# A change to a kernel

A Trainium2 kernel in raw Bass. Each change is traced through the code before it is run; then its result is given, and at the end why.

## The inputs

From the reference program:

~~~python
kernel_name = 'mk_decoder_preln_d2_seqx_r4_066f32'
~~~

The reference program's inputs, by name, type and shape:

~~~text
x: float32 [2, 512, 256]
ctx_1024: float32 [2, 1024, 256]
mask_Bx1x1xS2_if1: int32 [2, 1, 1, 1024]
L0_attn_norm_w: float32 [256]
L0_attn_r_w1: float32 [32, 256]
L0_attn_r_b1: float32 [32]
L0_attn_r_w2: float32 [3, 32]
L0_attn_r_b2: float32 [3]
L0_attn_in_proj_w: float32 [1160, 256]
L0_attn_conv_w: float32 [640, 4]
L0_attn_conv_b: float32 [640]
L0_attn_dt_bias: float32 [8]
L0_attn_A_log: float32 [8]
L0_attn_D_param: float32 [8]
L0_attn_gnorm_w: float32 [512]
L0_attn_out_proj_w: float32 [256, 512]
L0_xattn_wq: float32 [256, 256]
L0_xattn_bq: float32 [256]
L0_xattn_wk: float32 [256, 256]
L0_xattn_bk: float32 [256]
L0_xattn_wv: float32 [256, 256]
L0_xattn_bv: float32 [256]
L0_xattn_wo: float32 [256, 256]
L0_xattn_bo: float32 [256]
L0_ffn_w_router: float32 [256, 8]
L0_ffn_b_router: float32 [8]
L0_ffn_w1: float32 [8, 256, 512]
L0_ffn_b1: float32 [8, 512]
L0_ffn_w2: float32 [8, 512, 256]
L0_ffn_b2: float32 [8, 256]
L1_attn_proj_q: float32 [8, 256, 128]
L1_attn_proj_k: float32 [256, 128]
L1_attn_proj_v: float32 [256, 128]
L1_attn_proj_o: float32 [8, 256, 128]
L1_xattn_Wq: float32 [256, 256]
L1_xattn_Wkv: float32 [32, 256]
L1_xattn_Wc: float32 [256, 256]
L1_ffn_Wr: float32 [8, 256]
L1_ffn_W1: float32 [8, 256, 1024]
L1_ffn_b1: float32 [8, 1024]
L1_ffn_Wo: float32 [1024, 256]
L1_ffn_bo: float32 [256]
L1_ffn_gamma: float32 [256]
L1_ffn_beta: float32 [256]
~~~

## The kernel

This version passes the check below. Parts that the changes do not touch are left out, as marked.

~~~python
from contextlib import ExitStack
import concourse.bass as bass
from concourse import mybir
ALU = mybir.AluOpType
ACT = mybir.ActivationFunctionType
AX = mybir.AxisListType
F32 = mybir.dt.float32
BF16 = mybir.dt.bfloat16
I32 = mybir.dt.int32
U32 = mybir.dt.uint32
U16 = mybir.dt.uint16
P = 128
B, S, D = 2, 512, 256
T = B * S
NT = T // P
TB = S // P
AREA = 16384
# ... lines 18 to 23 stand in the diff
    def link(self, ins):
        self.n += 1
        ins.then_inc(self.sem, 1)
        self.eng.wait_ge(self.sem, self.n)
# ... lines 28 to 37 left out
def normalise_vector(dve, src, dst, mv, rstd, rstd_ready, normed, first=0):
# ... lines 39 to 47 left out
        tiles = slice(b * TB, (b + 1) * TB)
# ... lines 49 to 53 left out
class NextStatistics:
    LN_EPS = 1e-05
    def __init__(self, sh, sem):
        self.sh = sh
        self.st6_ready, self.var_ready, self.eps_added, self.rstd_ready = (
            sem("next_" + n) for n in ("st6_ready", "var_ready", "eps_added", "rstd_ready"))
# ... lines 60 to 67 left out
    def gpsimd(self, pool, batches=range(B)):
# ... lines 69 to 78 stand in the diff
                last = pe.transpose(PS[:, KD * b + k, i * P:(i + 1) * P],
                                    XN[:, b * TB + i, k * P:(k + 1) * P], ident[:, :])
            last.then_inc(done, 1)
def spare_matmuls(pe, sh, bank, n):
    for i in range(n):
        pe.matmul(sh.PS[:, bank, :], sh.identb[:, :], sh.identb[:, :].unsqueeze(1).to_broadcast([P, TB, P]), start=True,
                  stop=True, skip_group_check=True)
class Shared:
    pass
class Area:
    def __init__(self, whole):
        self.whole, self.used = whole, 0
    def take(self, shape, dt=F32):
        words = 1
        for n in shape[1:]:
            words *= n
        words = words * mybir.dt.size(dt) // 4
        flat = self.whole[0:shape[0], self.used:self.used + words]
        self.used += words
        if dt != F32:
            flat = flat.bitcast(dt)
        names = "abcd"[:len(shape) - 1]
        return flat.rearrange(f"p ({' '.join(names)}) -> p {' '.join(names)}", **dict(zip(names, shape[1:])))
class ExpertWeights:
    EXP = 8
    def __init__(self, nc, ctx, sh, A, layer):
        self.first = layer == 0
        self.pre = "e_" if self.first else "g_"
        self.F = 512 if self.first else 1024
        self.KF = self.F // P
        area = Area(sh.area)
        self.W1 = area.take([P, KD, self.EXP * self.F])
        self.W2 = area.take([P, self.KF, self.EXP * D]) if self.first else None
        self.A = A
        self.loaded = ctx.enter_context(nc.semaphore(self.pre + "weights_loaded"))
        self.loads = (2 if self.first else 1) * self.EXP
# ... lines 115 to 123 left out
class StageSemaphores:
    def __init__(self, nc):
        self.nc, self.held = nc, []
    def enter_context(self, semaphore):
        handle = semaphore.__enter__()
        self.held.append((semaphore, handle))
        return handle
    def clear(self):
        nums = sorted(h.num for _, h in self.held)
        starts = [n for n in nums if n - 1 not in nums]
        ends = [n + 1 for n in nums if n + 1 not in nums]
        for lo, hi in zip(starts, ends):
            self.nc.all_engine_barrier(sems_to_clear=range(lo, hi))
        self.release()
    def release(self):
        for semaphore, _ in self.held:
            semaphore.__exit__(None, None, None)
def mamba_stage(nc, ctx, sh, A):
    HEADS, HD, DI, DS, TAPS = 8, 64, 512, 64, 4
# ... lines 143 to 149 left out
    PS, X, XN, XT, ident, identb = sh.PS, sh.X, sh.XN, sh.XT, sh.ident, sh.identb
    stage = ExitStack()
    mhalf = sh.mhalf
    def sb(name, shape, dt=F32):
        return stage.enter_context(nc.sbuf_tensor("m_" + name, shape, dt))
    def sem(name):
        return ctx.enter_context(nc.semaphore("m_" + name))
    area, early = Area(sh.area), Area(sh.early)
    XC = [early.take([P, B, PAD + S]) for n in range(2)]
    CV = [early.take([P, B, S]) for n in range(2)]
    w_in = early.take([P, KD, 2 * DI + 2 * DS + HEADS])
# ... lines 161 to 168 left out
    tri, ones = sb("tri", [P, P]), sb("ones", [P, P])
# ... lines 170 to 178 left out
    lg, mxl, pr, psm = sb("lg", [P, B, 3]), sb("mxl", [P, B]), sb("pr", [P, B, 3]), sb("psm", [P, B])
    pmam = sb("pmam", [P, B])
    dtf, dtb = sb("dtf", [HEADS, T]), sb("dtb", [HEADS, 1])
    ab, sp, dt, dA, La, R1, wend, expLa, dec, dw = (
        sb(n, [P, NT, HEADS]) for n in ("ab", "sp", "dt", "dA", "La", "R1", "wend", "expLa", "dec", "dw"))
# ... lines 184 to 195 left out
    small_in, w_in_in, w_out_in, sel_in = (sem(n) for n in ("small_in", "w_in_in", "w_out_in", "sel_in"))
    set_done, var_ready, eps_added, rstd_ready, normed = (
        sem(n) for n in ("set_done", "var_ready", "eps_added", "rstd_ready", "normed"))
    xT_done, xT_ready, masks_made = sem("xT_done"), sem("xT_ready"), sem("masks_made")
    hid_mm, hid_ready, hidB_ready, lg_mm, lg_ready, pr_exp, pr_ready = (
        sem(n) for n in ("hid_mm", "hid_ready", "hidB_ready", "lg_mm", "lg_ready", "pr_exp", "pr_ready"))
    dt_mm, dt_taken, dtT_mm, sp_ready, negA_ready, dA_ready = (
        sem(n) for n in ("dt_mm", "dt_taken", "dtT_mm", "sp_ready", "negA_ready", "dA_ready"))
    nwc_in, dev_ready = sem("nwc_in"), sem("dev_ready")
    la_mm, wend_ready, ltok_ready, lp_mm, lp_ready, dl_ready, dec_ready, dw_ready, dr_ready = (
        sem(n) for n in ("la_mm", "wend_ready", "ltok_ready", "lp_mm", "lp_ready", "dl_ready", "dec_ready",
                         "dw_ready", "dr_ready"))
    proj_done, proj_taken, conv_ready, silu_ready = (
        sem(n) for n in ("proj_done", "proj_taken", "conv_ready", "silu_ready"))
    bg_mm, bg_ready = sem("bg_mm"), sem("bg_ready")
    xh_mm, xd_ready, xt_copied, xds_ready, xhd_ready = (
        sem(n) for n in ("xh_mm", "xd_ready", "xt_copied", "xds_ready", "xhd_ready"))
    d_mm, e_ready, w_ready, y_mm, y_ready, yg_ready = (
        sem(n) for n in ("d_mm", "e_ready", "w_ready", "y_mm", "y_ready", "yg_ready"))
    i_mm, t1_ready, t1_sum, st_mm, sd_ready, st_ready = (
        sem(n) for n in ("i_mm", "t1_ready", "t1_sum", "st_mm", "sd_ready", "st_ready"))
    sq_ready, ms_ready, rms_ready, rr_ready = (sem(n) for n in ("sq_ready", "ms_ready", "rms_ready", "rr_ready"))
    ygT_mm, ygT_ready, out_mm, out_taken = (sem(n) for n in ("ygT_mm", "ygT_ready", "out_mm", "out_taken"))
# ... lines 219 to 504 left out
            def take(n):
                what, _, m = convs[n]
                w = cwbc[:, TAPS - 1:TAPS] if what == "bc" else cwx[:, m, TAPS - 1:TAPS]
                for b in range(B):
                    j = 2 * n + b
                    act.wait_ge(proj_done, j + 1)
                    src = PS[:, 4 + j % 4, :]
                    if b == 0 and n >= 2:
                        act.wait_ge(conv_ready, n - 1)
                    if j == 0:
                        act.wait_ge(set_done, 1)
                    act.activation(XC[n % 2][:, b, PAD:PAD + S], src, ACT.Copy)
                    if n >= 2:
                        act.wait_ge(silu_ready, n - 1)
                    act.activation(CV[n % 2][:, b, :], src, ACT.Identity, scale=w).then_inc(proj_taken, 1)
# ... lines 520 to 767 left out
HEADS, HD = 16, 16
GH = 4
NG = HEADS // GH
UNITS = B * NG
VW = HD + 1
MW = 32
# ... lines 774 to 779 left out
class Attention:
    def __init__(self, nc, ctx, stage, PS, name, NK, KH, ident, identb, loads, NQ=3, NKB=3):
        def sb(n, shape, dt=F32):
            return stage.enter_context(nc.sbuf_tensor(name + n, shape, dt))
        def sem(n):
            return ctx.enter_context(nc.semaphore(name + n))
        self.PS, self.ident, self.identb, self.loads = PS, ident, identb, loads
# ... lines 787 to 790 left out
        self.E = [sb(f"E{n}", [P, GH, S]) for n in range(2)]
        self.mx = sb("mx", [P, TB, GH, 2])
        self.m = sb("m", [P, TB, GH])
# ... lines 794 to 800 stand in the diff
            sem(n) for n in ("s_done", "max_done", "m_ready", "mT_done", "q_ready",
                             "st_done", "exp_done", "av_done", "o_copied", "oT_done", "o_normed", "rc_ready"))
# ... lines 803 to 814 left out
    def tensor(self, pe, between=None, meanwhile=None, prologue=None, during=None, before_maxima=None):
        PS, KT, C = self.PS, self.KT, self.C
# ... lines 817 to 867 left out
        def step(u):
            for kt in range(KT):
# ... lines 870 to 886 left out
                if u == UNITS - 1:
                    meanwhile(pe, kt, KT)
# ... lines 889 to 896 stand in the diff
        for u in range(UNITS):
            step(u)
        values(UNITS - 1, KT - 1)
# ... lines 900 to 904 left out
    def vector(self, dve, between=None, meanwhile=None, prologue=None, during=None):
        PS, C, KT = self.PS, self.C, self.KT
# ... lines 907 to 935 left out
        def normalise(u):
            src = PS[:, 7, :].rearrange("p (t j c) -> p t j c", t=TB, j=GH)
# ... lines 938 to 947 stand in the diff
# ... lines 948 to 971 left out
    def scalar(self, act, during=None):
        PS, KT = self.PS, self.KT
# ... lines 974 to 1001 left out
        for u in range(UNITS):
# ... lines 1003 to 1019 stand in the diff
            for qt in range(TB):
                last = pe.transpose(self.sh.PS[:, k, qt * P:(qt + 1) * P],
                                    self.sh.XN[:, b * TB + qt, k * P:(k + 1) * P], self.sh.ident[:, :])
            last.then_inc(self.oT_done, 1)
# ... lines 1024 to 1038 left out
                self.project(pe, range(n * TB // 2, (n + 1) * TB // 2))
# ... lines 1040 to 1054 stand in the diff
            dve.wait_ge(self.following.rstd_ready, 1)
            for i in range(TB):
                dve.tensor_scalar(sh.XN[:, i, :], sh.X[:, i, :], sh.mv[:, i, 0:1], sh.rstd[:, i:i + 1],
                                  ALU.subtract, ALU.mult).then_inc(self.first_normed, 1)
        for i in range(b * TB, (b + 1) * TB):
            dve.wait_ge(self.out_mm, i + 1)
            dve.tensor_tensor(sh.X[:, i, :], sh.X[:, i, :], sh.PS[:, self.bank(i), 0:D],
                              ALU.add).then_inc(self.out_taken, 1)
# ... lines 1063 to 1068 stand in the diff
        self.xn_ready, self.xT_done, self.xT_ready = (
            ctx.enter_context(nc.semaphore(name + n)) for n in ("xn_ready", "xT_done", "xT_ready"))
# ... lines 1071 to 1073 left out
    def stored(self, eng, b):
        if b >= self.first:
            eng.wait_ge(self.xn_ready, b + 1 - self.first)
    def tensor(self, pe):
# ... lines 1078 to 1086 stand in the diff
    RING = (6, 5, 3, 4, 7)
    FIRST = 2
    def __init__(self, nc, ctx, sh, A):
        def sem(n):
            return ctx.enter_context(nc.semaphore("keys_" + n))
        early = Area(sh.early)
        self.PS, self.A = sh.PS, A
        self.ctxT = early.take([P, KD, B * self.NK])
        self.wq, self.wk, self.wv = (early.take([P, KD, D]) for _ in range(3))
        early.used = 2 * (B * (3 + S) + B * S) + KD * 1160
        self.mask = early.take([P, B, self.NK])
        self.bq, self.bk = early.take([P, KD]), early.take([P, KD])
        self.ktc = early.take([TAIL_ROWS, 2])
        self.maski = self.mask.bitcast(I32)
        self.mask_in, self.wk_in, self.rest_in = sem("mask_in"), sem("wk_in"), sem("rest_in")
        self.ctx_in = [sem(f"ctx_in{b}") for b in range(B)]
        self.mm, self.masked = sem("mm"), sem("masked")
    def load(self, sp):
        A, NK = self.A, self.NK
# ... lines 1106 to 1128 left out
def cross_stage(nc, ctx, sh, A):
    NK = 1024
    PS, X, XN, XT, keys = sh.PS, sh.X, sh.XN, sh.XT, sh.keys
    stage = ExitStack()
    def sb(name, shape, dt=F32):
        return stage.enter_context(nc.sbuf_tensor("c_" + name, shape, dt))
    def sem(name):
        return ctx.enter_context(nc.semaphore("c_" + name))
    area = Area(sh.area)
    KT = NK // P
    wo, bo = sb("wo", [P, KD, D]), sb("bo", [P, D])
    VB = sb("VB", [P, UNITS, KT, GH, VW])
    loads = 1 + sum(map(len, KEY_SLOTS)) + 1 + sum(map(len, QUERY_SLOTS))
    at = Attention(nc, ctx, stage, PS, "c_a", NK, GH, sh.ident, sh.identb, loads)
    at.V = VB
# ... lines 1144 to 1146 left out
    KP = [area.take([P, B, KD, NK], BF16) for _ in range(3)]
    QP = [area.take([P, KD, T], BF16) for _ in range(3)]
    F, R = ([area.take([P, BANK]) for _ in range(4)] for _ in "FR")
    FK = [at.E[1][:, n, :] for n in range(2)]
# ... lines 1151 to 1156 stand in the diff
    p0_ready, p1_ready, p2_ready, r_ready = sem("p0_ready"), sem("p1_ready"), sem("p2_ready"), sem("r_ready")
    far_r_ready, far_p2_ready, xb_ready = sem("far_r_ready"), sem("far_p2_ready"), sem("xb_ready")
# ... lines 1159 to 1181 left out
    def value_rows(t):
        b, kt = divmod(t, KT)
        return VB[:, b * NG:(b + 1) * NG, kt, :, 0:HD]
    def spread_heads(src):
        return src.rearrange("p (g h c) -> p g h c", g=NG, h=GH)
# ... lines 1187 to 1193 stand in the diff
            def tails(u):
                sp.dma_start(at.Qs[u % 3][TAIL:ROWS, :, :].rearrange("r h n -> r (h n)").bitcast(U16),
                             A["q_tail"]).then_inc(at.loaded[u % 3], 16)
                sp.wait_ge(tails_set, u // NG + 1)
                sp.dma_start(at.Ks[u % 3][TAIL:ROWS, :, :], ktail[:, u // NG, :].unsqueeze(1)
                             .to_broadcast([TAIL_ROWS, GH, NK])).then_inc(at.loaded[u % 3], 16)
            def key_part(u, p):
                b, g = divmod(u, NG)
                src = KP[p][g % 2 * 64:g % 2 * 64 + 64, b, g // 2, :]
                for slot in KEY_SLOTS[p]:
                    sp.dma_start(at.Ks[u % 3][slot * HD:(slot + 1) * HD, :, :], src).then_inc(at.loaded[u % 3], 16)
            def query_part(u, p):
                b, g = divmod(u, NG)
                src = QP[p][g % 2 * 64:g % 2 * 64 + 64, g // 2, b * S:(b + 1) * S]
# ... lines 1208 to 1223 left out
            sp.dma_start(wo[:, :, :], A["c_wo"]).then_inc(wo_in, 16)
            sp.dma_start(bo[:, :], A["c_bo"]).then_inc(wo_in, 16)
            sp.dma_start(bvc[:, :, :], A["c_bv"]).then_inc(wo_in, 16)
# ... lines 1227 to 1232 stand in the diff
        @block.gpsimd
        def _(pool):
            pool.memset(VB[:, :, :, :, HD:VW], 1.0).then_inc(v_ones, 1)
# ... lines 1236 to 1290 left out
            def prologue(dve, c):
                for n in {0: (5,), 2: (6,), 3: (7,)}.get(c, ()):
                    take_far_keys(n)
# ... lines 1294 to 1296 left out
        def _(act):
# ... lines 1298 to 1368 left out
            act.activation(bvo[:, :], bank("bo", 0)[:, 0:D], ACT.Copy).then_inc(a_taken, 1)
            def late_values(act, u, kt):
                if kt == 4 and u < UNITS // B:
# ... lines 1372 to 1377 stand in the diff
                pe.wait_ge(xn_ready, b + 1)
                for k in range(KD):
                    j = KD * b + k
                    if j >= 3:
                        pe.wait_ge(xT_ready, j - 2)
# ... lines 1383 to 1404 left out
            def make_values(t, dst):
                for k in range(KD):
                    last = pe.matmul(dst, ctxT[:, k, t * P:(t + 1) * P], wv[:, k, :], start=(k == 0), stop=(k == KD - 1),
                                     skip_group_check=True)
# ... lines 1409 to 1412 left out
            pe.wait_ge(keys.rest_in, 80)
            make_queries(0)
            transposes(1)
            make_keys(4)
# ... lines 1417 to 1423 stand in the diff
                    make_keys(5 + c)
                if 4 <= c < 8:
                    for t in range(2 * (c - 4), 2 * (c - 3)):
                        make_values(t, ring("v", t)[:, 0:D])
                if c == 8:
                    dst = ring("bo", 0)
                    pe.wait_ge(wo_in, 48)
                    for k in range(KD):
                        last = pe.matmul(dst[:, 0:D], bvc[:, k, :], wo[:, k, :], start=(k == 0), stop=(k == KD - 1))
                    last.then_inc(bo_mm, 1)
# ... lines 1434 to 1465 left out
    PS, X, XN, XT = sh.PS, sh.X, sh.XN, sh.XT
    stage = ExitStack()
    def sb(name, shape, dt=F32):
        return stage.enter_context(nc.sbuf_tensor("s_" + name, shape, dt))
    def sem(name):
        return ctx.enter_context(nc.semaphore("s_" + name))
    queries = sh.queries = FirstQueries(nc, sh.held, sem, sh, A)
    nm = Norm(nc, ctx, sh, "s_n")
    nm.xn_loaded = sh.xn_back
    following = NextStatistics(sh, sem)
    wq, wo = sb("wq", [P, H, KD, DK]), sb("wo", [P, H, D])
# ... lines 1477 to 1485 left out
    wq_in, wo_in = sem("wq_in"), sem("wo_in")
# ... lines 1487 to 1489 left out
        sem(n) for n in ("s_mm", "mx_ready", "nmx_ready", "p_ready", "rs_ready", "pn_ready", "t_mm", "pt_ready"))
# ... lines 1491 to 1674 left out
    def __init__(self, nc, ctx, A):
        def sb(n, shape):
            return ctx.enter_context(nc.sbuf_tensor("ctx_" + n, shape, F32))
        NK = A["h_ctxT"].shape[2]
        self.NKT = NK // P
        self.ctxT = sb("T", [P, KD, NK])
        self.w = sb("w", [P, KD, 2 * HD])
        self.kv = sb("kv", [P, self.NKT, 2 * HD])
        self.rows = nc.dram_tensor("ctx_rows", [NK, 2 * HD], F32, kind="Internal").ap()
        self.loaded, self.mm, self.ready, self.stored = (
            ctx.enter_context(nc.semaphore("ctx_" + n)) for n in ("loaded", "mm", "ready", "stored"))
        self.A = A
# ... lines 1687 to 1703 left out
    def __init__(self, nc, ctx, sem, sh, A):
        self.w = ctx.enter_context(nc.sbuf_tensor("hq_w", [P, KD, D], F32))
        self.QF = ctx.enter_context(nc.sbuf_tensor("hq_QF", [P, KD, T], F32))
        self.sh, self.A = sh, A
        self.w_in, self.normed, self.xT_done, self.xT_ready, self.mm, self.ready = (
            sem("hq_" + n) for n in ("w_in", "normed", "xT_done", "xT_ready", "mm", "ready"))
# ... lines 1710 to 1712 left out
        sh = self.sh
# ... lines 1714 to 1719 left out
        PS = self.sh.PS
# ... lines 1721 to 1732 left out
    def scalar(self, act):
        for k in range(KD):
            act.wait_ge(self.xT_done, k + 1)
            act.activation(self.sh.XT[:, k, 0:S], self.sh.PS[:, k, :], ACT.Copy).then_inc(self.xT_ready, 1)
        for m in range(KD):
            act.wait_ge(self.mm, m + 1)
            act.activation(self.QF[:, m, 0:S], self.sh.PS[:, 2 + m, :], ACT.Copy).then_inc(self.ready, 1)
def hard_cross_stage(nc, ctx, sh, A):
    NK = 1024
    PS, X, XN, XT = sh.PS, sh.X, sh.XN, sh.XT
    stage = ExitStack()
    def sb(name, shape, dt=F32):
        return stage.enter_context(nc.sbuf_tensor("h_" + name, shape, dt))
    def sem(name):
        return ctx.enter_context(nc.semaphore("h_" + name))
    wq, QF = sh.queries.w, sh.queries.QF
    wc = sb("wc", [P, KD, D])
# ... lines 1750 to 1752 left out
    at = Attention(nc, ctx, stage, PS, "h_a", S, 1, sh.ident, sh.identb, loads, NQ, B)
    at.V, at.value_unit, at.key_buffer = V, lambda u: u // NG, lambda u: u // NG
# ... lines 1755 to 1763 left out
    wc_in = sem("wc_in")
    xn_ready, xT_done, xT_ready = sem("xn_ready"), sem("xT_done"), sem("xT_ready")
# ... lines 1766 to 1770 left out
        sem(n) for n in ("ends_set", "ks_own", "ks_ready", "kT_mm", "k_ready", "v_ready"))
# ... lines 1772 to 1778 stand in the diff
# ... lines 1779 to 1784 left out
    with stage, nc.Block() as block:
# ... lines 1786 to 1791 stand in the diff
            def query_part(u, p):
                b, g = divmod(u, NG)
                src = QP[p][g % 2 * 64:g % 2 * 64 + 64, g // 2, b * S:(b + 1) * S]
                for slot in QUERY_SLOTS[p]:
                    sp.dma_start(at.Qs[u % NQ][slot * HD:(slot + 1) * HD, :, :], src).then_inc(at.loaded[u % NQ], 16)
# ... lines 1797 to 1871 left out
            def prologue(dve, c):
                if c < TB - 1:
                    best(TB + 1 + c)
# ... lines 1875 to 1880 left out
        def _(act):
# ... lines 1882 to 1913 left out
            def during(act, u, kt):
                if (u, kt) == (0, 2):
# ... lines 1916 to 1921 stand in the diff
                pe.wait_ge(xn_ready, TB)
                for k in range(KD):
# ... lines 1924 to 1926 left out
                    last.then_inc(xT_done, 1)
# ... lines 1928 to 1957 left out
# ... lines 1958 to 1966 stand in the diff
                if (u, kt) == (0, 1):
                    pe.wait_ge(at.q_ready, GH // 2)
                    pe.wait_ge(at.q_upper_ready, GH // 2)
# ... lines 1970 to 1982 left out
    def __init__(self, nc, ctx, stage, PS, pre, bank):
        def sb(n, shape, dt=F32):
            return stage.enter_context(nc.sbuf_tensor(pre + n, shape, dt))
        def sem(n):
            return ctx.enter_context(nc.semaphore(pre + n))
        W = self.W
        self.bank = PS[:, bank, :]
        self.const = sb("const", [P, 3 * W + 2 * P + 2 * NT + 1])
        c = Area(self.const)
        self.tri, self.iota_m = c.take([P, P]), c.take([P, P])
        self.iota, self.iotaP, self.trash = c.take([P, W]), c.take([P, W]), c.take([P, W])
        self.reverse, self.next_tile, self.rowid = c.take([P, NT]), c.take([P, NT]), c.take([P, 1])
        self.ge, self.TH = sb("ge", [P, NT, W]), sb("TH", [P, NT, W])
        self.tile1, self.r = sb("tile1", [P, NT]), sb("r", [P, NT])
        self.R = sb("R", [P, NT, P], BF16)
        self.V = sb("V", [P, NT, 2, W], BF16)
        self.d, self.src = sb("d", [P, W]), sb("src", [P, W], U32)
        self.V_ready, self.R_ready, self.mm, self.src_ready = (sem(n) for n in ("V_ready", "R_ready", "mm", "src_ready"))
# ... lines 2001 to 2006 left out
        c.link(dve.scalar_tensor_tensor(out=self.r[:, :], in0=self.tile1[:, :], scalar=-float(P), in1=slotf[:, :],
                                        op0=ALU.mult, op1=ALU.add))
# ... lines 2009 to 2029 left out
        c.link(dve.scalar_tensor_tensor(out=self.d[:, :], in0=self.bank[:, W:2 * W], scalar=float(P), in1=self.d[:, :],
                                        op0=ALU.mult, op1=ALU.add))
        dve.tensor_scalar(self.src[:, :], self.d[:, :], -float(P), 0.0, ALU.add, ALU.max).then_inc(self.src_ready, 1)
def experts0_stage(nc, ctx, sh, A):
    sh.context = Context(nc, sh.held, A)
    sh.wk, sh.wv = (sh.held.enter_context(nc.sbuf_tensor("s_" + n, [P, KD, P], F32)) for n in ("wk", "wv"))
    weights = sh.weights[0]
    EXP, F, KF = weights.EXP, weights.F, weights.KF
    TILES = SLOT_TILES
    RING = 3
    PS, X, XN, XT = sh.PS, sh.X, sh.XN, sh.XT
    stage = ExitStack()
    def sb(name, shape, dt=F32):
        return stage.enter_context(nc.sbuf_tensor("e_" + name, shape, dt))
    def sem(name):
        return ctx.enter_context(nc.semaphore("e_" + name))
# ... lines 2046 to 2054 stand in the diff
    lg, ex = sb("lg", [P, NT, EXP]), sb("ex", [P, NT, EXP])
    top, first_of = sb("top", [P, NT]), sb("first_of", [P, NT])
    hit = sb("hit", [P, NT, EXP])
    OHb = sb("OHb", [P, NT, EXP], BF16)
# ... lines 2059 to 2062 left out
    count = sb("count", [P, EXP])
    cmp_ = sb("cmp", [P, EXP, EXP])
    tiles, upto, base = sb("tiles", [P, EXP]), sb("upto", [P, EXP]), sb("base", [P, EXP])
# ... lines 2066 to 2075 left out
    Zs = [sb(f"Z{n}", [P, 2 * D]) for n in range(RING)]
# ... lines 2077 to 2084 stand in the diff
        sem(n) for n in ("rows_stored", "dest_ready", "vp_ready", "prob_mm", "prob_ready"))
    xsT_mm, xsT_ready, w1_mm, h_sum, hT_mm, hT_ready, w2_mm = (
        sem(n) for n in ("xsT_mm", "xsT_ready", "w1_mm", "h_sum", "hT_mm", "hT_ready", "w2_mm"))
    xb_ready, z_ready, st_ready, var_ready, eps_added, rstd_ready, out_ready = (
        sem(n) for n in ("xb_ready", "z_ready", "st_ready", "var_ready", "eps_added", "rstd_ready", "out_ready"))
# ... lines 2090 to 2096 left out
        return slice(half * D, (half + 1) * D)
# ... lines 2098 to 2104 stand in the diff
            for b in range(B):
                i = slice(b * TB, (b + 1) * TB)
                nm.stored(sp, b)
                sp.dma_start(whole[:, i, rows_of(0)], XN[:, i, :]).then_inc(rows_stored, 16)
            sp.dma_start(B1[:, :], A["e_b1"].to_broadcast([P, EXP * F])).then_inc(b_in, 16)
            sp.dma_start(B2[:, :], A["e_b2"]).then_inc(b_in, 16)
# ... lines 2111 to 2157 left out
        def _(dve):
# ... lines 2159 to 2169 stand in the diff
            turn = inv.reverse.unsqueeze(1).to_broadcast(wide)
            c.link(dve.tensor_tensor(hit[:, :, :], lg[:, :, :], best, ALU.is_ge))
            c.link(dve.tensor_tensor(hit[:, :, :], hit[:, :, :], turn, ALU.mult))
            c.link(dve.tensor_reduce(first_of[:, :], hit[:, :, :], AX.X, ALU.max))
            dve.tensor_tensor(OHb[:, :, :], turn, first_of[:, :].unsqueeze(2).to_broadcast(wide),
# ... lines 2175 to 2181 stand in the diff
            dve.wait_ge(ones_set, 2)
            c.link(dve.tensor_tensor_scan(upto[:, :], one8[:, :], tiles[:, :], 0.0, ALU.mult, ALU.add))
            c.link(dve.tensor_tensor(base[:, :], upto[:, :], tiles[:, :], ALU.subtract))
# ... lines 2185 to 2273 left out
                    take_x(t + 2)
# ... lines 2275 to 2287 stand in the diff
            hot = OHb[:, :, :].rearrange("p i e -> p (i e)")
            pe.matmul(PS[:, 5, 0:NT * EXP], trib[:, :], hot, start=True, stop=False, skip_group_check=True)
            for i in range(1, NT):
# ... lines 2291 to 2297 stand in the diff
                pe.wait_ge(vp_ready, 3)
# ... lines 2299 to 2350 left out
def experts1_stage(nc, ctx, sh, A):
    sh.held.close()
    weights = sh.weights[1]
    EXP, F, KF = weights.EXP, weights.F, weights.KF
# ... lines 2355 to 2358 left out
    PS, X, XN, XT = sh.PS, sh.X, sh.XN, sh.XT
    SR = sh.XX[:, :].rearrange("p (t c) -> p t c", t=NT)
    stage = ExitStack()
    def sb(name, shape, dt=F32):
        return stage.enter_context(nc.sbuf_tensor("g_" + name, shape, dt))
    def sem(name):
# ... lines 2365 to 2371 stand in the diff
    trib, ones = sb("trib", [P, P], BF16), sb("ones", [P, P], BF16)
# ... lines 2373 to 2375 left out
    lg = sb("lg", [P, NT, EXP])
    top, first_of = sb("top", [P, NT]), sb("first_of", [P, NT])
    hit = sb("hit", [P, NT, EXP])
    OHb = sb("OHb", [P, NT, EXP], BF16)
    count, upto, base = sb("count", [P, EXP]), sb("upto", [P, EXP]), sb("base", [P, EXP])
# ... lines 2381 to 2396 left out
    Yo = [sb(f"Yo{n}", [P, D]) for n in range(2)]
# ... lines 2398 to 2405 stand in the diff
        sem(n) for n in ("xn_stored", "rows_stored", "pair_src_ready", "ids_ready"))
# ... lines 2407 to 2409 left out
        sem(n) for n in ("xsT_mm", "xsT_ready", "w1_mm", "h_sum", "h_ready", "h_added"))
# ... lines 2411 to 2416 left out
        return 7 if t < NT - 1 else 0
# ... lines 2418 to 2424 stand in the diff
                i = slice(b * TB, (b + 1) * TB)
                nm.stored(sp, b)
                sp.dma_start(xn_rows.rearrange("(t p) c -> p t c", p=P)[:, i, :], XN[:, i, :]).then_inc(xn_stored, 16)
            sp.dma_start(B1[:, :], A["g_b1"].to_broadcast([P, EXP * F])).then_inc(b1_in, 16)
            whole = rows.rearrange("(t p) c -> p t c", p=P)
# ... lines 2430 to 2436 left out
        def _(pool):
# ... lines 2438 to 2441 left out
            def gather(p):
                if p >= RING:
                    pool.wait_ge(xsT_mm, p - RING + 1)
                src = inv.src if p == 0 else pair_src
# ... lines 2446 to 2454 left out
            def add_rest(t):
                pool.wait_ge(rest_gathered[t % 4], 16 * (t // 4 + 1))
                pool.tensor_tensor(SR[:, t, 0:D], SR[:, t, 0:D], B2[:, :], ALU.add).then_inc(rest_ready, 1)
# ... lines 2458 to 2464 stand in the diff
                if t == 0:
# ... lines 2466 to 2491 left out
        def _(dve):
# ... lines 2493 to 2495 left out
            dve.wait_ge(const_in, 16)
# ... lines 2497 to 2503 stand in the diff
            c.link(dve.tensor_tensor(hit[:, :, :], hit[:, :, :], turns, ALU.mult))
            c.link(dve.tensor_reduce(first_of[:, :], hit[:, :, :], AX.X, ALU.max))
            dve.tensor_tensor(OHb[:, :, :], turns, first_of[:, :].unsqueeze(2).to_broadcast(wide),
# ... lines 2507 to 2513 stand in the diff
# ... lines 2514 to 2637 left out
# ... lines 2638 to 2650 stand in the diff
            hot = OHb[:, :, :].rearrange("p i e -> p (i e)")
            pe.matmul(PS[:, 5, 0:NT * EXP], trib[:, :], hot, start=True, stop=False, skip_group_check=True)
            for i in range(1, NT):
# ... lines 2654 to 2660 stand in the diff
# ... lines 2661 to 2724 left out
    A = {}
# ... lines 2726 to 2757 left out
        A[n] = dim_major(A[n])
# ... lines 2759 to 2766 left out
    A["e_small"] = np.concatenate([ktile(I["L0_ffn_w_router"]).reshape(P, -1), rows(I["L0_ffn_b_router"])], axis=1)
# ... lines 2768 to 2775 left out
    A["g_wr"] = ktile(I["L1_ffn_Wr"].T)
# ... lines 2777 to 2792 left out
    sh.const_in = ctx.enter_context(nc.semaphore("const_in"))
    sh.x_in = [ctx.enter_context(nc.semaphore(f"x_in{b}")) for b in range(B)]
# ... lines 2795 to 2805 left out
def decoder(nc, A, out, stages=None):
    ctx = ExitStack()
    with ctx:
        sh = Shared()
        sh.PS = ctx.enter_context(nc.psum_tensor("PS", [P, 8, BANK], F32))
        sh.XX = ctx.enter_context(nc.sbuf_tensor("X", [P, 2 * NT * D], F32))
        sh.X, sh.XN = (sh.XX[:, h * NT * D:(h + 1) * NT * D].rearrange("p (t c) -> p t c", t=NT) for h in range(2))
        sh.XT = ctx.enter_context(nc.sbuf_tensor("XT", [P, KD, T], F32))
# ... lines 2814 to 2816 left out
        sh.ident = ctx.enter_context(nc.sbuf_tensor("ident", [P, P], F32))
        sh.identb = ctx.enter_context(nc.sbuf_tensor("identb", [P, P], BF16))
        sh.area = ctx.enter_context(nc.sbuf_tensor("area", [P, AREA], F32))
# ... lines 2820 to 2822 left out
# ... lines 2823 to 2840 stand in the diff
# ... lines 2841 to 2851 left out
~~~

## The check

Each version is built for the chip and then run in the instruction-level simulator with its race detector on. The run must end, and the outputs must be finite and agree with the reference within bounds. A version can fail by a data race, a semaphore race, a deadlock, NaN or inf, wrong values, a read of memory that it has not written, or a refusal by the build. The simulator fills memory that was never written with NaN and refuses most reads of bytes that still belong to an earlier tile.

## Change 1, to the kernel above

~~~diff
--- before.py
+++ after.py
@@ -18,6 +18,7 @@
 EARLY = 8488
 KD = D // P
 BANK = 512
+ROUTER_BANK, EXPERTS = 6, 8
 class Chain:
     def __init__(self, eng, sem):
         self.eng, self.sem, self.n = eng, sem, 0
@@ -69,10 +70,10 @@
         inverse_deviations_gpsimd(pool, self.sh.mhalf, self.sh.mv, self.sh.rstd, self.LN_EPS,
                                   self.var_ready, self.eps_added, self.rstd_ready, batches)
 def transposes_tensor(pe, PS, XN, ident, ready, per_batch, done, loaded=None, first=0):
-    for b in range(B):
+    for b in range(first, B):
         if loaded is not None:
             pe.wait_ge(loaded[b], 16)
-        elif b >= first:
+        else:
             pe.wait_ge(ready, (b + 1 - first) * per_batch)
         for k in range(KD):
             for i in range(TB):
@@ -794,7 +795,6 @@
         self.MT = sb("MT", [P, TB, GH, MW], BF16)
         self.Oraw = sb("Oraw", [P, S])
         self.rc = sb("rc", [P, TB, GH])
-        self.Otok = sb("Otok", [P, UNITS, TB, GH * HD])
         self.loaded = [sem(f"loaded{n}") for n in range(NQ)]
         (self.s_done, self.max_done, self.m_ready, self.mT_done, self.q_ready,
          self.st_done, self.exp_done, self.av_done, self.o_copied, self.oT_done, self.o_normed, self.rc_ready) = (
@@ -889,8 +889,8 @@
         for c in range(C + 1):
             for j in range(GH):
                 scores(c // C, c % C, j)
-            if prologue:
-                prologue(pe, c)
+                if prologue:
+                    prologue(pe, c, j)
         if between:
             between()
         maxima_transposes(0)
@@ -938,10 +938,11 @@
             dve.wait_ge(self.oT_done, u + 1)
             dve.reciprocal(self.rc[:, :, :], src[:, :, :, HD]).then_inc(self.rc_ready, 1)
             dve.wait_ge(self.rc_ready, u + 1)
+            b, g = divmod(u, NG)
+            self.wait_rows_read(dve, b)
             dve.tensor_tensor(
-                self.Otok[:, u, :, :].rearrange("p t (j c) -> p (t j) c", j=GH),
-                PS[:, 7, :].rearrange("p (t c) -> p t c", c=MW)[:, :, 0:HD],
-                self.rc[:, :, :].rearrange("p t j -> p (t j)").unsqueeze(2).to_broadcast([P, TB * GH, HD]),
+                self.XN[:, b * TB:(b + 1) * TB, g * GH * HD:(g + 1) * GH * HD].rearrange("p t (j c) -> p t j c", j=GH),
+                src[:, :, :, 0:HD], self.rc[:, :, :].unsqueeze(3).to_broadcast([P, TB, GH, HD]),
                 ALU.mult).then_inc(self.o_normed, 1)
         def step(u):
             for kt in range(KT):
@@ -1003,17 +1004,19 @@
             step(u)
         copy_output(UNITS - 1)
 class OutputProjection:
-    def __init__(self, at, sh, sem, w, w_in, w_loads, biased=None):
+    def __init__(self, at, sh, sem, w, w_in, w_loads, router, router_in, biased=None):
         self.biased = biased
+        self.router, self.router_in = router, router_in
         self.following = NextStatistics(sh, sem)
         self.at, self.sh, self.w, self.w_in, self.w_loads = at, sh, w, w_in, w_loads
-        self.o_placed, self.oT_done, self.oT_ready, self.out_mm, self.out_taken, self.first_normed = (
-            sem("po_" + n) for n in ("o_placed", "oT_done", "oT_ready", "out_mm", "out_taken", "first_normed"))
+        self.oT_done, self.oT_ready, self.out_mm, self.out_taken, self.first_normed = (
+            sem("po_" + n) for n in ("oT_done", "oT_ready", "out_mm", "out_taken", "first_normed"))
+        self.first_xT_done, self.first_xT_ready = sem("po_first_xT_done"), sem("po_first_xT_ready")
     @staticmethod
     def bank(i):
         return i % 2 if i < TB else 2 + i % 4
     def transposes(self, pe, b):
-        pe.wait_ge(self.o_placed, b + 1)
+        pe.wait_ge(self.at.o_normed, (b + 1) * NG)
         if b > 0:
             pe.wait_ge(self.out_taken, TB * b)
         for k in range(KD):
@@ -1040,15 +1043,30 @@
     def tensor(self, pe):
         self.transposes(pe, 1)
         self.project(pe, range(TB, NT))
-        spare_matmuls(pe, self.sh, 7, 12)
+        self.first_logits(pe)
+        spare_matmuls(pe, self.sh, 7, 4)
+    def first_logits(self, pe):
+        PS, XN, XT = self.sh.PS, self.sh.XN, self.sh.XT
+        pe.wait_ge(self.first_normed, TB)
+        for k in range(KD):
+            for i in range(TB):
+                last = pe.transpose(PS[:, k, i * P:(i + 1) * P], XN[:, i, k * P:(k + 1) * P], self.sh.ident[:, :])
+            last.then_inc(self.first_xT_done, 1)
+        pe.wait_ge(self.router_in, 16)
+        pe.wait_ge(self.first_xT_ready, KD)
+        router_products(pe, PS, XT, self.router, range(TB))
+    def scalar(self, act):
+        sh = self.sh
+        act.wait_ge(self.oT_done, KD * B)
+        act.activation(sh.XT[:, KD - 1, S:T], sh.PS[:, KD - 1, :], ACT.Copy).then_inc(self.oT_ready, 1)
+        for k in range(KD):
+            act.wait_ge(self.first_xT_done, k + 1)
+            act.activation(sh.XT[:, k, 0:S], sh.PS[:, k, :], ACT.Copy).then_inc(self.first_xT_ready, 1)
     def vector(self, dve, b):
         sh = self.sh
-        dve.wait_ge(self.at.o_normed, (b + 1) * NG)
         if self.biased is not None:
             dve.wait_ge(self.biased, 1)
-        dve.tensor_copy(sh.XN[:, b * TB:(b + 1) * TB, :].rearrange("p t (g c) -> p g t c", g=NG),
-                        self.at.Otok[:, b * NG:(b + 1) * NG, :, :]).then_inc(self.o_placed, 1)
-        for k in range(KD):
+        for k in range(KD - b):
             dve.wait_ge(self.oT_done, b * KD + k + 1)
             dve.tensor_copy(sh.XT[:, k, b * S:(b + 1) * S], sh.PS[:, k, :]).then_inc(self.oT_ready, 1)
         if b == 1:
@@ -1063,6 +1081,12 @@
             self.following.tile(dve, i, self.out_taken, i + 1)
         if b == 1:
             dve.wait_ge(self.first_normed, TB)
+def router_products(pe, PS, XT, w, tiles):
+    for i in tiles:
+        for k in range(KD):
+            last = pe.matmul(PS[:, ROUTER_BANK, i * EXPERTS:(i + 1) * EXPERTS], XT[:, k, i * P:(i + 1) * P], w[:, k, :],
+                             start=(k == 0), stop=(k == KD - 1), skip_group_check=True)
+    return last
 class Norm:
     def __init__(self, nc, ctx, sh, name, first=0):
         self.sh, self.xn_loaded, self.first = sh, None, first
@@ -1078,9 +1102,9 @@
         transposes_tensor(pe, self.sh.PS, self.sh.XN, self.sh.ident, self.xn_ready, 1, self.xT_done, self.xn_loaded,
                           self.first)
     def scalar(self, act):
-        for g in range(KD * B):
+        for g in range(KD * self.first, KD * B):
             b, k = divmod(g, KD)
-            act.wait_ge(self.xT_done, g + 1)
+            act.wait_ge(self.xT_done, g + 1 - KD * self.first)
             act.activation(self.sh.XT[:, k, b * S:(b + 1) * S], self.sh.PS[:, g, :], ACT.Copy).then_inc(self.xT_ready, 1)
 class EarlyKeys:
     NK = 1024
@@ -1151,6 +1175,7 @@
     RK = [at.E[1][:, 2 + n, :] for n in range(2)]
     RQ = at.E[0][:, 0, :]
     xn_ready, xT_done, xT_ready = sem("xn_ready"), sem("xT_done"), sem("xT_ready")
+    router_in = sem("router_in")
     wo_in, tails_set, v_ones = sem("wo_in"), sem("tails_set"), sem("v_ones")
     q_mm, v_mm, bo_mm = sem("q_mm"), sem("v_mm"), sem("bo_mm")
     k_taken, q0_taken, a_taken = sem("k_taken"), sem("q0_taken"), sem("a_taken")
@@ -1187,7 +1212,8 @@
     def late_bank(t):
         return PS[:, 7, t % 2 * D:(t % 2 + 1) * D]
     VLATE = KT // (UNITS // B)
-    projection = OutputProjection(at, sh, sem, wo, wo_in, 3, xb_ready)
+    projection = OutputProjection(at, sh, sem, wo, wo_in, 3, sh.router[0], router_in, xb_ready)
+    at.XN, at.wait_rows_read = XN, lambda dve, b: dve.wait_ge(xT_done, KD * (b + 1))
     with stage, nc.Block() as block:
         @block.sync
         def _(sp):
@@ -1227,6 +1253,7 @@
             at.sync(sp, load, lambda: None)
             for n in range(3):
                 sp.wait_ge(at.loaded[n], 16 * loads * len(range(n, UNITS, 3)))
+            sp.dma_start(sh.router_small[:, :], A["e_small"]).then_inc(router_in, 16)
             sp.wait_ge(xb_ready, 1)
             for e in range(ExpertWeights.EXP):
                 sh.weights[0].load_expert(sp, e)
@@ -1372,6 +1399,7 @@
                     for t in range(KT + VLATE * u, KT + VLATE * (u + 1)):
                         take_values(t)
             at.scalar(act, during=late_values)
+            projection.scalar(act)
         @block.tensor
         def _(pe):
             def transposes(b):
@@ -1417,7 +1445,9 @@
             make_keys(5)
             make_queries(1)
             pe.wait_ge(xT_ready, KD * B)
-            def prologue(pe, c):
+            def prologue(pe, c, j):
+                if j < GH - 1:
+                    return
                 if c in (0, 3):
                     make_queries(2 + c // 3)
                 if c in (1, 2):
@@ -1772,7 +1802,9 @@
     found = [sem(f"found{b}") for b in range(B)]
     NQC = B * KD
     at.wait_values = lambda pe, b: pe.wait_ge(v_ready, b + 1)
-    projection = OutputProjection(at, sh, sem, wc, wc_in, 1)
+    router_in = sem("router_in")
+    projection = OutputProjection(at, sh, sem, wc, wc_in, 1, sh.router[1], router_in)
+    at.XN, at.wait_rows_read = XN, lambda dve, b: dve.wait_ge(xT_done, KD * b)
     def chunk(n):
         b, m = divmod(n, KD)
         return slice(None), m, slice(b * S, (b + 1) * S)
@@ -1786,6 +1818,7 @@
         @block.sync
         def _(sp):
             sp.dma_start(wc[:, :, :], A["h_wc"]).then_inc(wc_in, 16)
+            sp.dma_start(sh.router[1], A["g_wr"]).then_inc(router_in, 16)
             def tails(u):
                 sp.dma_start(at.Qs[u % NQ][TAIL:ROWS, :, :].rearrange("r h n -> r (h n)").bitcast(U16),
                              A["q_tail"]).then_inc(at.loaded[u % NQ], 16)
@@ -1916,6 +1949,7 @@
                     take_keys(1)
             act.wait_ge(far_p2_ready, NQC - 1)
             at.scalar(act, during=during)
+            projection.scalar(act)
         @block.tensor
         def _(pe):
             def transposes():
@@ -1958,9 +1992,11 @@
             context_scores(TB)
             found_keys(0)
             context_scores(TB + 1)
-            def prologue(pe, c):
-                if c < TB - 2:
+            def prologue(pe, c, j):
+                if c < TB - 2 and j == GH - 1:
                     context_scores(TB + 2 + c)
+                if c == TB - 1 and j == 2:
+                    spare_matmuls(pe, sh, 3, 10)
             def between():
                 pe.wait_ge(idx_ready, NT)
             def during(pe, u, kt):
@@ -2046,9 +2082,7 @@
     nm = Norm(nc, ctx, sh, "e_n", 1)
     inv = SlotInverse(nc, ctx, stage, PS, "e_inv_", 3)
     W1, W2 = weights.W1, weights.W2
-    small = sb("small", [P, KD * EXP + EXP])
-    area = Area(small)
-    wr, br = area.take([P, KD, EXP]), area.take([P, EXP])
+    wr, br = sh.router[0], sh.router_bias
     B1, B2 = sb("B1", [P, EXP * F]), sb("B2", [P, EXP * D])
     trib, ones = sb("trib", [P, P], BF16), sb("ones", [P, P], BF16)
     one8 = sb("one8", [P, EXP])
@@ -2077,8 +2111,7 @@
     st6, mv, rstd = sb("st6", [P, TILES, 6]), sb("mv", [P, TILES, 2]), sb("rstd", [P, TILES])
     rows_in = nc.dram_tensor("e_rows_in", [T, 2 * D], F32, kind="Internal").ap()
     rows_out = nc.dram_tensor("e_rows_out", [T + SLOTS, 2 * D], F32, kind="Internal").ap()
-    const_in, small_in, b_in, ones_set, trib_made = (
-        sem(n) for n in ("const_in", "small_in", "b_in", "ones_set", "trib_made"))
+    const_in, b_in, ones_set, trib_made = (sem(n) for n in ("const_in", "b_in", "ones_set", "trib_made"))
     own, lg_mm, oh_ready, lg_ready, ex_ready, rank_mm, ext_ready = (
         sem(n) for n in ("own", "lg_mm", "oh_ready", "lg_ready", "ex_ready", "rank_mm", "ext_ready"))
     rows_stored, dest_ready, vp_ready, prob_mm, prob_ready = (
@@ -2098,7 +2131,6 @@
     with stage, nc.Block() as block:
         @block.sync
         def _(sp):
-            sp.dma_start(small[:, :], A["e_small"]).then_inc(small_in, 16)
             sp.dma_start(inv.const[:, :], A["inv_const"]).then_inc(const_in, 16)
             whole = rows_in.rearrange("(t p) c -> p t c", p=P)
             sp.dma_start(whole[:, :, rows_of(1)], X[:, :, :]).then_inc(rows_stored, 16)
@@ -2159,11 +2191,10 @@
             nm.vector(dve)
             c = Chain(dve, own)
             wide = [P, NT, EXP]
-            dve.wait_ge(small_in, 16)
             dve.wait_ge(const_in, 16)
             dve.tensor_copy(trib[:, :], inv.tri).then_inc(trib_made, 1)
             dve.wait_ge(lg_mm, 1)
-            c.link(dve.tensor_tensor(lg[:, :, :], PS[:, 4, 0:NT * EXP].rearrange("p (i e) -> p i e", i=NT),
+            c.link(dve.tensor_tensor(lg[:, :, :], PS[:, ROUTER_BANK, 0:NT * EXP].rearrange("p (i e) -> p i e", i=NT),
                                      br.unsqueeze(1).to_broadcast(wide), ALU.add))
             c.link(dve.tensor_reduce(top[:, :], lg[:, :, :], AX.X, ALU.max))
             best = top[:, :].unsqueeze(2).to_broadcast(wide)
@@ -2175,7 +2206,7 @@
                               ALU.is_equal).then_inc(oh_ready, 1)
             dve.tensor_tensor(lg[:, :, :], lg[:, :, :], best, ALU.subtract).then_inc(lg_ready, 1)
             dve.wait_ge(rank_mm, 1)
-            c.link(dve.tensor_copy(count[:, :], PS[:, 6, 0:EXP]))
+            c.link(dve.tensor_copy(count[:, :], PS[:, 4, 0:EXP]))
             c.link(dve.tensor_tensor(cmp_[:, :, :], count[:, :].unsqueeze(2).to_broadcast([P, EXP, EXP]),
                                      inv.iotaP[:, 0:EXP].unsqueeze(1).to_broadcast([P, EXP, EXP]), ALU.is_gt))
             c.link(dve.tensor_reduce(tiles[:, :], cmp_[:, :, :], AX.X, ALU.add))
@@ -2275,13 +2306,8 @@
         @block.tensor
         def _(pe):
             nm.tensor(pe)
-            pe.wait_ge(small_in, 16)
-            for i in range(NT):
-                pe.wait_ge(nm.xT_ready, KD * (i // TB + 1))
-                for k in range(KD):
-                    last = pe.matmul(PS[:, 4, i * EXP:(i + 1) * EXP], XT[:, k, i * P:(i + 1) * P], wr[:, k, :],
-                                     start=(k == 0), stop=(k == KD - 1), skip_group_check=True)
-            last.then_inc(lg_mm, 1)
+            pe.wait_ge(nm.xT_ready, KD)
+            router_products(pe, PS, XT, wr, range(TB, NT)).then_inc(lg_mm, 1)
             pe.wait_ge(oh_ready, 1)
             pe.wait_ge(ones_set, 2)
             pe.wait_ge(trib_made, 1)
@@ -2291,7 +2317,7 @@
                 pe.matmul(PS[:, 5, i * EXP:NT * EXP], ones[:, :], hot[:, 0:(NT - i) * EXP], start=False,
                           stop=(i == NT - 1), skip_group_check=True)
             for i in range(NT):
-                last = pe.matmul(PS[:, 6, 0:EXP], ones[:, :], OHb[:, i, :], start=(i == 0), stop=(i == NT - 1))
+                last = pe.matmul(PS[:, 4, 0:EXP], ones[:, :], OHb[:, i, :], start=(i == 0), stop=(i == NT - 1))
             last.then_inc(rank_mm, 1)
             inv.tensor(pe)
             def spread_probabilities():
@@ -2365,7 +2391,7 @@
         return ctx.enter_context(nc.semaphore("g_" + name))
     nm = Norm(nc, ctx, sh, "g_n", 1)
     inv = SlotInverse(nc, ctx, stage, PS, "g_inv_", 7)
-    wr = sb("wr", [P, KD, EXP])
+    wr = sh.router[1]
     W1 = weights.W1
     W2 = sb("W2", [P, KF, D])
     B1, B2 = sb("B1", [P, EXP * F]), sb("B2", [P, D])
@@ -2398,8 +2424,8 @@
     xn_rows = nc.dram_tensor("g_xn_rows", [T, D], F32, kind="Internal").ap()
     rows = nc.dram_tensor("g_rows", [T, 2 * D], F32, kind="Internal").ap()
     out_rows = sh.out.rearrange("p i d -> (p i) d")
-    wr_in, iota_in, b1_in, w2_in, rest_in, ones_set, hall_zero = (
-        sem(n) for n in ("wr_in", "iota_in", "b1_in", "w2_in", "rest_in", "ones_set", "hall_zero"))
+    iota_in, b1_in, w2_in, rest_in, ones_set, hall_zero = (
+        sem(n) for n in ("iota_in", "b1_in", "w2_in", "rest_in", "ones_set", "hall_zero"))
     own, lg_mm, oh_ready, rank_mm, ext_ready, trib_made, const_in = (
         sem(n) for n in ("own", "lg_mm", "oh_ready", "rank_mm", "ext_ready", "trib_made", "const_in"))
     xn_stored, rows_stored, pair_src_ready, ids_ready = (
@@ -2418,7 +2444,6 @@
     with stage, nc.Block() as block:
         @block.sync
         def _(sp):
-            sp.dma_start(wr[:, :, :], A["g_wr"]).then_inc(wr_in, 16)
             sp.dma_start(inv.const[:, :], A["inv_const"]).then_inc(const_in, 16)
             sp.dma_start(iota[:, :], A["iota"]).then_inc(iota_in, 16)
             for b in range(B):
@@ -2458,7 +2483,7 @@
                 pool.tensor_tensor(SR[:, t, D:2 * D], SR[:, t, D:2 * D], gb[:, 1, :], ALU.add).then_inc(rest_ready, 1)
             for p in range(RING):
                 gather(p)
-            pool.wait_ge(nm.xT_done, KD * B)
+            pool.wait_ge(nm.xT_done, KD)
             for p in range(RING, PAIRS):
                 gather(p)
                 t = p - RING - 3
@@ -2497,7 +2522,7 @@
             dve.wait_ge(iota_in, 16)
             dve.tensor_copy(trib[:, :], inv.tri).then_inc(trib_made, 1)
             dve.wait_ge(lg_mm, 1)
-            c.link(dve.tensor_copy(lg[:, :, :], PS[:, 4, 0:NT * EXP].rearrange("p (i e) -> p i e", i=NT)))
+            c.link(dve.tensor_copy(lg[:, :, :], PS[:, ROUTER_BANK, 0:NT * EXP].rearrange("p (i e) -> p i e", i=NT)))
             c.link(dve.tensor_reduce(top[:, :], lg[:, :, :], AX.X, ALU.max))
             turns = inv.reverse.unsqueeze(1).to_broadcast(wide)
             c.link(dve.tensor_tensor(hit[:, :, :], lg[:, :, :], top[:, :].unsqueeze(2).to_broadcast(wide), ALU.is_ge))
@@ -2507,7 +2532,7 @@
                               ALU.is_equal).then_inc(oh_ready, 1)
             NE = NT * EXP
             dve.wait_ge(rank_mm, 1)
-            c.link(dve.tensor_copy(count[:, :], PS[:, 6, 0:EXP]))
+            c.link(dve.tensor_copy(count[:, :], PS[:, 4, 0:EXP]))
             dve.wait_ge(ones_set, 2)
             c.link(dve.tensor_tensor_scan(upto[:, :], one8[:, :], count[:, :], 0.0, ALU.mult, ALU.add))
             c.link(dve.tensor_tensor(base[:, :], upto[:, :], count[:, :], ALU.subtract))
@@ -2638,13 +2663,8 @@
         @block.tensor
         def _(pe):
             nm.tensor(pe)
-            pe.wait_ge(wr_in, 16)
-            for i in range(NT):
-                pe.wait_ge(nm.xT_ready, KD * (i // TB + 1))
-                for k in range(KD):
-                    last = pe.matmul(PS[:, 4, i * EXP:(i + 1) * EXP], XT[:, k, i * P:(i + 1) * P], wr[:, k, :],
-                                     start=(k == 0), stop=(k == KD - 1), skip_group_check=True)
-            last.then_inc(lg_mm, 1)
+            pe.wait_ge(nm.xT_ready, KD)
+            router_products(pe, PS, XT, wr, range(TB, NT)).then_inc(lg_mm, 1)
             pe.wait_ge(oh_ready, 1)
             pe.wait_ge(ones_set, 2)
             pe.wait_ge(trib_made, 1)
@@ -2654,7 +2674,7 @@
                 pe.matmul(PS[:, 5, i * EXP:NT * EXP], ones[:, :], hot[:, 0:(NT - i) * EXP], start=False,
                           stop=(i == NT - 1), skip_group_check=True)
             for i in range(NT):
-                last = pe.matmul(PS[:, 6, 0:EXP], ones[:, :], OHb[:, i, :], start=(i == 0), stop=(i == NT - 1))
+                last = pe.matmul(PS[:, 4, 0:EXP], ones[:, :], OHb[:, i, :], start=(i == 0), stop=(i == NT - 1))
             last.then_inc(rank_mm, 1)
             inv.tensor(pe)
             spare_matmuls(pe, sh, 0, 9)
@@ -2823,18 +2843,24 @@
         sh.xn_back = [ctx.enter_context(nc.semaphore(f"xn_back{b}")) for b in range(B)]
         sh.x_back = ctx.enter_context(nc.semaphore("x_back"))
         sh.out = out
+        router = Area(ctx.enter_context(nc.sbuf_tensor("router", [P, (2 * KD + 1) * EXPERTS], F32)))
+        sh.router_small = router.whole[:, 0:(KD + 1) * EXPERTS]
+        sh.router = [router.take([P, KD, EXPERTS])]
+        sh.router_bias = router.take([P, EXPERTS])
+        sh.router.append(router.take([P, KD, EXPERTS]))
         sh.held = ctx.enter_context(ExitStack())
         constants(nc, ctx, sh, A)
         sh.early_held = ctx.enter_context(ExitStack())
         sh.early = sh.early_held.enter_context(nc.sbuf_tensor("early", [P, EARLY], F32))
         sh.keys = EarlyKeys(nc, ctx, sh, A)
         stages = STAGES if stages is None else stages
-        for n, s in enumerate(stages):
-            s(nc, own := StageSemaphores(nc), sh, A)
-            if n + 1 < len(stages):
+        own = StageSemaphores(nc)
+        for s in stages:
+            s(nc, own, sh, A)
+            if s in (cross_stage, hard_cross_stage):
                 own.clear()
-            else:
-                own.release()
+                own = StageSemaphores(nc)
+        own.release()
 def kernel(**inputs):
     import numpy as _np
     import concourse.bacc as _bacc
~~~

### Trace

1. Hunks in order.
   - `ROUTER_BANK, EXPERTS = 6, 8`.
   - `transposes_tensor` starts at `first`.
   - `Otok` is gone, and the PE prologue gains `j`.
   - `normalise` writes XN after `wait_rows_read`.
   - `OutputProjection` drops `o_placed` and adds `first_xT_done`, `first_xT_ready`, `first_logits` and a ScalarE half.
   - `router_products` is new, and `Norm.scalar` is offset by `first`.
   - Cross: `router_in`, the `e_small` load, `projection.scalar`.
   - Hard cross: the same with `g_wr`, plus 10 spare matmuls in bank 3.
   - Experts 0 and 1: logits in bank 6, count in bank 4, router loads removed; in experts 1 the pool wait lowered to KD.
   - Decoder: `router` tensor; semaphores cleared only after the two cross stages.

2. Norm counts with first=1. PE runs only b=1, waits `ready` for (1+1-1)*1 = 1, and increments `xT_done` twice, writing banks 2 and 3. ScalarE runs g=2,3 and waits g+1-2 = 1, 2. PE then waits `xT_ready` KD = 2, which is exactly reached. With first=0 the numbers are the old ones. The pool's `wait_ge(nm.xT_done, KD)` matches the new total; the old 4 would have hung. Whether another left-out line of an expert stage still waits for 4 cannot be read.

3. The `normalise` operands. Output is XN[p, t, j, c] with steps 256, 16, 1. Input is bank 7 as (t 4, j 4, c 32) cut to 16. rc is broadcast over c. That is three free dims for each operand. The Trainium skill's page on DVE scalar operands and state gives this instruction three 3-D patterns, and the SBUF page says partitions are counted apart by the channel count, so three free pairs fit. Only one tensor input is in PSUM. Columns g*64 to g*64+63 for g=0..3 fill D=256, the same layout the removed copy produced.

4. Does the write into XN overtake a reader? In cross, unit 0 waits `xT_done` 2 and unit 4 waits 4. The stage's `transposes(b)` handles j = KD*b+k, so 2 and 4 mark the ends of batches 0 and 1. In hard cross, b=0 waits 0: batch 0 was transposed by FirstQueries a stage earlier, and DVE has since followed PE scores through `s_done`. For b=1 it waits 2; `transposes()` there waits `xn_ready` TB and increments per k, reaching 2. The semaphores order these reads and writes.

5. `o_placed` removed. PE now waits `o_normed` 4 and 8. DVE increments it once per unit in order, so 4 means units 0..3 are in XN. The old wait also implied that DVE had passed its earlier reads of banks 0 and 1. PE calls `meanwhile` only at u == UNITS-1. By then the last unit's scores have had maxima and `m_ready` behind them, as its prepared queries depend on those maxima. The precise placement lies in left-out lines; no printed line shows an outstanding read. The `biased` wait stays before the X additions.

6. XT for batch 1 is now split. DVE takes k in range(1) with `oT_done` 3; ScalarE waits `oT_done` 4 and copies bank 1 to XT[:, 1, S:T]. Both increment `oT_ready`: DVE 2+1, ScalarE 1, total 4. Could a PE wait be met by either? A wait for 4 needs all of them; a wait for 3 could be met by the wrong engine. `project` is left out. A tile's product needs both k, so a wait for KD*(b+1) would be safe, but the line is unseen.

7. `first_logits`. PE waits `first_normed` 4, then transposes into banks 0 and 1. Last readers: DVE additions of tiles 0..3, covered by `out_taken` 4 in `transposes(1)`; the DVE bank 0 copy precedes `first_normed` on DVE with increments; the ScalarE bank 1 copy is needed by the products of tiles 4..7 that precede. Tiles 4..7 use 2 + i%4, banks 2..5. ScalarE overwrites XT[:, k, 0:S] after `first_xT_done`, a PE increment behind all projection reads; the TensorE page states that matmuls complete in order. Normalised XN batch 0 is written by DVE after `oT_done` 3, so the batch 0 output transposes are finished.

8. Deadlock at the tail? PE transposes(1) needs `o_normed` 8. ScalarE reaches `projection.scalar` after `at.scalar`. DVE needs `oT_done` 3 and `rstd_ready` from the pool. PE then needs `first_normed` and `first_xT_ready` 2, each produced ahead of anything dependent on PE's later work. No cycle.

9. Bank 6 carries logits across the stage border. Tile i writes columns 8i..8i+7, k=0 starting, k=1 adding. The PSUM page says a start clears bits over the bank but not data; each tile ends both products before the next start, so columns 0..31 survive tiles 4..7 later. Between them come spare matmuls in bank 7 and transposes in banks 2 and 3. Expert slot inverses use banks 3 and 7. DVE reads 64 columns after `lg_mm`.

10. Count in bank 4. Matmuls write it after `oh_ready`, DVE copies it after `rank_mm`. PE's next item is `inv.tensor`, whose inputs DVE derives from that count. Later bank 4 writers therefore follow the read. Bank 6 reuse follows `oh_ready`, after the logits were read.

11. Router data. `e_small` has 16+8 = 24 columns; `router_small` is (2+1)*8 = 24. `router[1]` begins at word 24 and takes 16, total 40, matching (2*2+1)*8. PE waits `router_in` 16 in both stages. DVE reads the bias without `small_in`, but `lg_mm` comes from PE, which passed `router_in`, and `own.clear()` after cross is a barrier. Size grows by 160 bytes while each attention loses 8*4*64*4 = 8192 bytes.

12. Prologue with `j`. Cross returns for j<3, so calls occur at c=0..8 as before. Hard: `context_scores` at c=0,1 with j=3, as before. At c=3, j=2 ten matmuls fill bank 3. Might DVE still be reading context scores there? DVE's `best(7)` follows chunk 2. The score at c=3, j=2 waits for some maximum, but the bank rings of `scores` and `context_scores` are left out. Ordering cannot be closed from print; nothing printed shows a live reader. This is the riskiest new write.

13. Stage clears. Mamba's semaphores stay held through cross, and experts 0, self and hard cross share one set. Names differ by prefix (m_, c_, e_, s_, h_), and each group's semaphores are held together and cleared before their ids can be used again, so each starts at zero. Printed mamba semaphores number about 67, cross about 50; the three-stage group is perhaps 160 plus global ones, against the 256 on the core, of which some are reserved. SBUF reuse between uncleared stages now rests on the end of `nc.Block()`; whether that holds the engines is not printed.

14. Weighing. Counts, shapes and bank lifetimes agree wherever printed. Open points are bank 3 in the hard prologue, `project`'s wait, and the dropped stage barriers. The riskiest access whose order is visible, `normalise` into XN, is closed by `wait_rows_read`. A pass is forecast; a data race would be the first alternative.

Verdict before the run: it passes the check (chance of passing: 72 in 100).

### Result

The version passed the check. It also gave the right result on a Trainium2 chip.

## Why change 1 passed

A near version deadlocked:

~~~text
DeadlockException: Deadlock detected!
simulate(): machine quiescent with 5 timeline(s) still parked — deadlock:
  Core 0: PL is stuck at I-11042 (EventSemaphore, just before kernel.py:2473): g_nxT_done (Sem244) is 2 and must be >= 4. Everything found on this core that adds to it has run; PE I-12080 (Matmult, kernel.py:80) is the last in program order.
  Core 0: PE is stuck at I-12225 (EventSemaphore, just before kernel.py:2688): g_gathered0 (Sem141) is 16 and must be >= 32. PL I-11045 (DMACopy, kernel.py:2473) would add 16, but comes 2 instructions after I-11042, where PL is stuck; 3 more instructions would add to it.
[cut]
~~~

From that version to this one:

~~~diff
--- before.py
+++ after.py
@@ -2484,5 +2484,5 @@
             for p in range(RING):
                 gather(p)
-            pool.wait_ge(nm.xT_done, KD * B)
+            pool.wait_ge(nm.xT_done, KD)
             for p in range(RING, PAIRS):
                 gather(p)
~~~

`Norm` is built with `first=1` in both expert stages. After the change `transposes_tensor` loops `range(first, B)`, so it covers batch 1 alone and `last.then_inc(done, 1)` runs KD = 2 times. `g_nxT_done` can therefore never exceed 2. Before the change the loop ran over both batches and reached 4, so `pool.wait_ge(nm.xT_done, KD * B)` was satisfiable.

This version lowers that wait to `pool.wait_ge(nm.xT_done, KD)`, which the second group of transposes meets. It also lowers PE's wait to `pe.wait_ge(nm.xT_ready, KD)` and offsets the one in `Norm.scalar` by `KD * self.first`.

The near version differs only in keeping `KD * B`. Its message says `g_nxT_done` "is 2 and must be >= 4" and that everything that adds to it has run. PL parks at I-11042, before the remaining `gather(p)` calls. PE then parks on `g_gathered0`, at 16 against 32, because PL's DMACopy I-11045 comes after the stuck wait.

The rule is that a wait may not exceed all the increments that can reach its semaphore. It follows from the code's counts, and the message confirms it.

The trace in hindsight. The forecast was right. Step 2 decided it: two increments, and "the old 4 would have hung", exactly as the near run shows. 

The pass settles for the checker the open wait in `project` (step 6), bank 3 in the hard prologue (step 12), the dropped barriers and semaphore total (step 13), and any unseen wait for 4 (step 2). Step 5 also rested on left-out lines, step 13's 160 was an estimate, and step 3 took the operand form from a page that names it only in passing. The chip run gave right values, which does not prove each of those orders.

To carry over. When a change makes a loop skip iterations that increment a semaphore, recount its new total and compare every wait on it, on every engine, including waits that only pace unrelated work such as Pool gathers.
